# A change to a kernel

A Trainium2 kernel in raw Bass. Each change is traced through the code before it is run; then its result is given, and at the end why.

## The inputs

From the reference program:

~~~python
kernel_name = 'mk_conv_attn_hybrid_d4_conv_nchw256_r2_570b21'
~~~

The reference program's inputs, by name, type and shape:

~~~text
x: float32 [4, 128, 32, 32]
L0_conv_Wq: float32 [128, 128]
L0_conv_Wk: float32 [128, 128]
L0_conv_Wv: float32 [128, 128]
L0_conv_bq: float32 [128]
L0_conv_bk: float32 [128]
L0_conv_bv: float32 [128]
L1_conv_dw_w: float32 [3, 128, 1, 3, 3]
L1_conv_dw_b: float32 [3, 128]
L1_conv_pw_w: float32 [3, 384, 128]
L1_conv_pw_b: float32 [3, 384]
L1_conv_pos_w: float32 [3, 128, 1, 3, 3]
L1_conv_pos_b: float32 [3, 128]
L1_conv_fusion_w: float32 [128, 384]
L1_conv_fusion_b: float32 [128]
L2_attn_WQ: float32 [128, 128]
L2_attn_WK: float32 [128, 128]
L2_attn_WV: float32 [128, 128]
L2_ffn_gate_w: float32 [128, 16]
L2_ffn_gate_b: float32 [16]
L2_ffn_w1: float32 [16, 128, 256]
L2_ffn_w2: float32 [16, 128, 256]
L2_ffn_w3: float32 [16, 256, 128]
L3_attn_edge_index: int32 [2, 32768]
L3_attn_edge_attr: float32 [32768, 3]
L3_attn_Wq: float32 [128, 128]
L3_attn_bq: float32 [128]
L3_attn_Wk: float32 [128, 128]
L3_attn_bk: float32 [128]
L3_attn_Wv: float32 [128, 128]
L3_attn_bv: float32 [128]
L3_attn_Wo: float32 [128, 128]
L3_attn_bo: float32 [128]
L3_attn_We: float32 [3, 8]
L3_attn_be: float32 [8]
L3_ffn_router_w: float32 [8, 128]
L3_ffn_w1: float32 [8, 128, 128]
L3_ffn_b1: float32 [8, 128]
L3_ffn_w2: float32 [8, 128, 128]
L3_ffn_b2: float32 [8, 128]
~~~

## The kernel

This version passes the check below. Parts that the changes do not touch are left out, as marked.

~~~python
import struct
from contextlib import ExitStack
import concourse.bass as bass
from concourse import mybir
F32 = mybir.dt.float32
BF16 = mybir.dt.bfloat16
U16 = mybir.dt.uint16
U32 = mybir.dt.uint32
I32 = mybir.dt.int32
ALU = mybir.AluOpType
ACT = mybir.ActivationFunctionType
AX = mybir.AxisListType
P = 128
B, C, H, W = 4, 128, 32, 32
N = H * W
TILES = B * N // P
HEADS, HD = 8, 16
# ... lines 18 to 31 left out
        for sem in self.sems:
# ... lines 33 to 36 left out
    def __init__(self, eng, sem, base=0):
        self.eng, self.sem, self.base, self.n = eng, sem, base, 0
# ... lines 39 to 42 left out
def hold(eng, sem, value, held):
    eng.wait_ge(sem, value)
    eng.sem_inc(held, 1)
# ... lines 46 to 53 left out
        self.nc, self.ctx, self.ins = nc, ctx, ins
# ... lines 55 to 63 left out
    def sb(self, name, shape, dt, ctx=None):
        return (ctx or self.ctx).enter_context(self.nc.sbuf_tensor(name, shape, dt))
    def psum(self, name, shape, ctx):
        return ctx.enter_context(self.nc.psum_tensor(f"{name}_bank", shape, F32))
    def sem(self, name, ctx):
        return ctx.semaphore(name)
# ... lines 70 to 87 left out
def group_norm(m, name, out_of, eps=1e-5):
    nc = m.nc
    with Stage(nc) as ctx:
        sb = lambda n, s, dt=F32: m.sb(f"{name}_{n}", s, dt, ctx)
# ... lines 92 to 105 left out
        def _(act):
            act.wait_ge(ready, 2)
            act.activation(tmp[:], rstd[:], ACT.Sqrt, bias=epsb[:]).then_inc(rooted, 1)
        @block.vector
        def _(dve):
# ... lines 111 to 119 left out
            step(dve.tensor_tensor(tmp[:], mv[:, :, 0], mv[:, :, 0], ALU.mult))
            step(dve.tensor_copy(moments[:, 0, :], mv[:, :, 0]))
            dve.tensor_tensor(moments[:, 1, :], mv[:, :, 1], tmp[:], ALU.add).then_inc(ready, 1)
            dve.wait_ge(summed, 1)
            step(dve.tensor_copy(flat(gm[:]), ps[:]))
            step(dve.tensor_tensor(tmp[:], gm[:, 0, :], gm[:, 0, :], ALU.mult))
# ... lines 126 to 128 left out
            for b in range(B):
                src, dst = out_of(b)
                last = dve.tensor_scalar(dst, src, gm[:, 0, b:b + 1], rstd[:, b:b + 1], ALU.subtract, ALU.mult)
            step(last)
def token_norm(m, name, keep=None, eps=1e-5):
    nc = m.nc
    G = 4
    with Stage(nc) as ctx:
        sb = lambda n, s, dt=F32: m.sb(f"{name}_{n}", s, dt, ctx)
        xn = keep if keep is not None else sb("xn", [P, TILES, C])
# ... lines 139 to 144 left out
        def _(dve):
# ... lines 146 to 155 left out
            for t in range(TILES):
                dve.tensor_scalar(xn[:, t, :], m.tt[:, t, :], mv[:, t, 0:1], rstd[:, t:t + 1], ALU.subtract, ALU.mult).then_inc(ready, 1)
        @block.scalar
        def _(act):
            act.wait_ge(ready, 1)
            act.activation(root[:], mv[:, :, 1], ACT.Sqrt, bias=epsb[:]).then_inc(rooted, 1)
# ... lines 162 to 174 left out
def one_head_attention(m, name, wq, wk, wv, bq, bk, bv, scale, causal, routed=None):
    nc = m.nc
    T = N // P
    with Stage(nc) as ctx:
        sb = lambda n, s, dt=F32: m.sb(f"{name}_{n}", s, dt, ctx)
# ... lines 180 to 267 left out
        def _(act):
            act.wait_ge(S["loaded"], 16 * (4 if causal else 6))
            def scale_out(b, t):
# ... lines 271 to 274 left out
                act.activation(out[t % 2][:], o_ps[:, 0:C], ACT.Copy, scale=inv[:, t:t + 1]).then_inc(S["scaled"], 1)
            with act.Fori(0, B) as b:
                act.wait_ge(S["qk_made"], b + 1)
                for i, to in enumerate((q, k)):
                    if causal:
                        act.activation(to[:], s_ps[i][:], ACT.Copy).then_inc(S["qk_kept"], 1)
                    else:
                        act.activation(to[:], s_ps[i][:], ACT.Identity, bias=bqk[:, i:i + 1]).then_inc(S["qk_kept"], 1)
                for t in range(T):
# ... lines 284 to 286 left out
                    if causal:
                        act.activation(prob[t % 2][:, 0:width(t)], s_ps[t % 2][:, 0:width(t)], ACT.Exp, bias=neg[:, t:t + 1], scale=scale).then_inc(S["exped"], 1)
                    else:
                        act.activation(prob[t % 2][:], s_ps[t % 2][:], ACT.Exp, bias=neg[:, t:t + 1], accum_out=rows[:, t:t + 1]).then_inc(S["exped"], 1)
# ... lines 291 to 296 left out
        def _(dve):
            dve.wait_ge(S["loaded"], 16 * (4 if causal else 6))
            def add_turned(b, t):
                dve.wait_ge(S["out_turned"], b * T + t + 1)
                tile = at(m.xc, b)[:, t * P:(t + 1) * P]
                dve.tensor_tensor(tile, r_ps[:, 0:P], tile, ALU.add).then_inc(S["added"], 1)
            PER = T * 4 if causal else 0
            with dve.Fori(0, B) as b:
# ... lines 305 to 309 left out
                else:
                    dve.tensor_tensor(v[:], t_ps[:], bvb[:].rearrange("p (o c) -> p o c", o=1).broadcast_to((P, T, C)), ALU.add).then_inc(S["v_kept"], 1)
                def maximum(t):
                    dve.wait_ge(S["scored"], b * T + t + 1)
                    if causal:
                        step(dve.tensor_reduce(neg[:, t:t + 1], s_ps[t % 2][:], AX.X, ALU.max))
                        dve.tensor_scalar(neg[:, t:t + 1], neg[:, t:t + 1], -scale, None, ALU.mult).then_inc(S["maxed"], 1)
                    else:
                        dve.tensor_reduce(neg[:, t:t + 1], s_ps[t % 2][:], AX.X, ALU.max, negate=True).then_inc(S["maxed"], 1)
                def add_output(t):
                    dve.wait_ge(S["mixed"], b * T + t + 1)
                    tile = at(m.xc, b)[:, t * C:(t + 1) * C]
                    dve.scalar_tensor_tensor(out=tile, in0=o_ps[:, 0:C], scalar=inv[:, t:t + 1], in1=tile, op0=ALU.mult,
                                             op1=ALU.add).then_inc(S["added"], 1)
                maximum(0)
                for t in range(T):
                    if causal:
                        dve.wait_ge(S["exped"], b * T + t + 1)
                        pr, n = prob[t % 2], width(t)
                        step(dve.tensor_tensor(pr[:, n - P:n], pr[:, n - P:n], tril[:], ALU.mult))
                        dve.scalar_tensor_tensor(out=pr[:, 0:n], in0=s_ps[t % 2][:, 0:n], scalar=0.0, in1=pr[:, 0:n], op0=ALU.not_equal,
                                                 op1=ALU.mult, accum_out=rows[:, t:t + 1]).then_inc(S["masked"], 1)
# ... lines 332 to 338 left out
                    if causal:
                        dve.wait_ge(S["masked"], b * T + t + 1)
                        step(dve.tensor_scalar(inv[:, t:t + 1], rows[:, t:t + 1], 1e-9, None, ALU.add))
# ... lines 342 to 354 left out
def turn_activations(m, name, out=None):
    nc = m.nc
    G = 4
    with Stage(nc) as ctx:
# ... lines 359 to 376 left out
        if out is not None:
# ... lines 378 to 393 left out
def many_heads_attention(m, name, n, scratch, out, scale, bias_parts=None):
# ... lines 395 to 397 left out
    KB = STACK + (3 if bias_parts is not None else 0)
# ... lines 399 to 410 left out
    with Stage(nc) as ctx:
        sb = lambda nm, s, dt=F32: m.sb(f"{name}_{nm}", s, dt, ctx)
# ... lines 413 to 432 left out
        held, held_pe, held_dve, norm_step = (m.sem(f"{name}_{x}", ctx) for x in ("held", "held_pe", "held_dve", "norm"))
# ... lines 434 to 468 left out
        def _(sp):
            sp.wait_ge(cleared, 2)
            if bias_parts is not None:
                for i in range(NBUF):
                    sp.dma_start(ks[STACK:KB, i, :], bias_parts.rearrange("l h n -> l (h n)")).then_inc(biased, 16)
            def load_qk(b, s, loaded):
                for parts, dram, slots in ((qs, scratch.q, Q_PART), (ks, scratch.k, K_PART)):
                    for slot, level in enumerate(slots):
                        to, src = parts[slot * HD:(slot + 1) * HD, b % NBUF, :], dram[b, level].rearrange("(g r) n -> r g n", r=HD)
                        if s is None:
                            to = to.rearrange("r (g n) -> r g n", g=8)
                        else:
                            to, src = to[:, 4 * s * n:4 * (s + 1) * n], src[:, 4 * s:4 * (s + 1), :]
                            if parts is qs:
# ... lines 483 to 519 left out
        def _(pe):
            if bias_parts is not None:
                pe.wait_ge(biased, 16 * NBUF)
            def wait(sem, value):
                if isinstance(value, int) and value <= 0:
                    return
                if TN < P:
                    hold(pe, sem, value, held_pe)
                else:
                    pe.wait_ge(sem, value)
            def emit(b, slots):
# ... lines 531 to 574 left out
                for k in range(slots):
# ... lines 576 to 579 left out
                    if of is not None:
# ... lines 581 to 584 left out
                    if at_ % T == T - 1 and turned is not None:
                        turn_maxima(turned, at_ // T)
                    if of is not None:
                        second_pass(of, place, (2, 3))
                    of, place = behind(b, k, LAG + 1)
                    if of is not None:
# ... lines 591 to 593 left out
        def _(pool):
            for rows in (qs, ks):
                pool.memset(rows[STACK:KM, :, :].rearrange("p b n -> p (b n)").bitcast(F32), TWO_ONES).then_inc(cleared, 1)
            if not whole:
                with pool.Fori(0, B) as b:
                    for s in range(2):
                        done = 2 * b + s + 1
                        half = out[:, s, bass.ds(b, 1), :].rearrange("p o n -> p (o n)")
                        hold(pool, kept, b * CPB + (s + 1) * NH, held)
                        pool.dma_start(sums_dram, out[HD:P:SLOT, s, bass.ds(b, 1), :].rearrange("p o n -> p (o n)")).then_inc(sums_out, 16)
                        hold(pool, sums_out, (rounds + done) * 16, held)
                        pool.dma_start(spread[:], sums_dram.rearrange("h (c q) -> (h c) q", q=SUMS)).then_inc(sums_in, 16)
                        hold(pool, inverted, done, held)
                        pool.dma_start(inverse_dram.rearrange("h (c q) -> (h c) q", q=SUMS), inverse[:]).then_inc(inverse_out, 16)
                        hold(pool, inverse_out, (rounds + done) * 16, held)
                        pool.dma_start(wide[s][:], inverse_dram.rearrange("h (o n) -> h o n", o=1).broadcast_to((4, SLOT, n))).then_inc(inverse_in, 16)
                        hold(pool, inverse_in, (rounds + done) * 16, held)
                        pool.tensor_tensor(half, half, wide[s][:], ALU.mult).then_inc(divided, 1)
                        hold(pool, divided, done, held)
        @block.scalar
        def _(act):
            def emit(b, slots):
                for k in range(slots):
                    of, place = behind(b, k, LAG)
                    if of is None:
                        continue
                    group = of * SLOTS + place
                    if not isinstance(group, int) or group >= 2:
                        act.wait_ge(mixed, group - 1)
                    for j in range(4):
                        act.wait_ge(scored, 4 * group + j + 1)
                        to = prob[(4 * (group if whole else place) + j) % 8]
                        act.activation(to[:], t_ps[score_bank(of, place, j)[0]][0:TN, 0:CH], ACT.Exp, scale=scale).then_inc(exped, 1)
            over_batches(act, emit)
        @block.vector
        def _(dve):
            def emit(b, slots):
                step = Chain(dve, dve_step, b * CPB * 3)
                done = first_use(b)
                uses = [0]
                def bank():
                    dve.wait_ge(first_made, done[0] + uses[0] + 1)
                    uses[0] += 1
                    return n_ps[(done[1] + uses[0] - 1) % 2]
                def maximum(u):
                    dve.tensor_reduce(mx[:, u % UC:u % UC + 1], bank()[0:TN, 0:n], AX.X, ALU.max, negate=True).then_inc(first_used, 1)
                def rows_of(c):
                    dve.wait_ge(first_used, done[0] + uses[0])
                    split_in_three(dve, step, mparts[:], mx[:], mrest[:]).then_inc(rows_ready, 1)
                    dve.wait_ge(rows_ready, b * CPB + c + 1)
                def keep_rows(of, c):
                    ps = bank()[:].bitcast(BF16)
                    dve.tensor_copy(mrows[(of * CPB + c if whole else c) % NROW][:].rearrange("a b c -> a (b c)"), ps[0:UC, 0:3 * TN]).then_inc(first_used, 1)
                    dve.wait_ge(first_used, done[0] + uses[0])
                    dve.sem_inc(rows_made, 1)
                def keep_output(of, c):
                    s, h = c // NH, c % NH
                    dve.wait_ge(mixed, of * SLOTS + (c + 1) * T)
                    to = out[:, s, bass.ds(of, 1), h * CH:(h + 1) * CH].rearrange("p o n -> p (o n)")
                    dve.tensor_copy(to, o_ps[:, 0:CH]).then_inc(kept, 1)
                def divide(of):
                    hold(dve, kept, (of + 1) * CPB, held_dve)
                    batch = out[:, :, of, :]
                    sums = wide[0][:].rearrange("p (s n) -> p s n", s=2)
                    normed = Chain(dve, norm_step, 4 * of)
                    for s in range(2):
                        last = dve.stream_shuffle(sums[:, s], batch[:, s], [HD + r % HD for r in range(SLOT)])
                        if s == 0:
                            normed(last)
                    hold(dve, norm_step, 4 * of + 1, held_dve)
                    normed(last)
                    normed(dve.reciprocal(wide[0][:], wide[0][:]))
                    normed(dve.tensor_tensor(batch, batch, sums, ALU.mult))
                def invert(of, s):
                    dve.wait_ge(sums_in, (rounds + 2 * of + s + 1) * 16)
                    dve.reciprocal(inverse[:], spread[:]).then_inc(inverted, 1)
                for k in range(slots):
                    if not over(b):
                        for u in range(R * k, R * (k + 1)):
                            maximum(u)
                    turned, place = behind(b, k, 1)
                    if place % T == T - 1 and turned is not None:
                        keep_rows(turned, place // T)
                    if not over(b) and k % T == T - 1:
                        rows_of(k // T)
                    of, place = behind(b, k, LAG + 1)
                    if of is not None and place % T == T - 1:
                        keep_output(of, place // T)
                        if whole and place == SLOTS - 1:
                            divide(of)
                    if not whole:
                        of, place = behind(b, k, LAG + 4)
                        if of is not None and place % (NH * T) == NH * T - 1:
                            invert(of, place // (NH * T))
            over_batches(dve, emit)
def head_inputs(m, name, n, scratch, wq, wk, wv, bq, bk, bv, k_scale=1.0, padded=None, taps=None):
    nc = m.nc
    TN, CH = min(P, n), min(512, n)
    T, NC = n // TN, n // CH
    with Stage(nc) as ctx:
        sb = lambda nm, s, dt=F32: m.sb(f"{name}_{nm}", s, dt, ctx)
        src, wqk, wvp, bqk, bvp = sb("src", [P, n]), sb("wqk", [P, 2, C]), sb("wvp", [P, 8, SLOT]), sb("bqk", [P, 2]), sb("bvp", [P, 8, SLOT])
# ... lines 696 to 704 stand in the diff
        zeroed, loaded, staged, qk_made, v_made, qk_kept, taken, cast, left, split, stored = (
            m.sem(f"{name}_{z}", ctx) for z in ("zeroed", "loaded", "staged", "qk_made", "v_made", "qk_kept", "taken", "cast", "left", "split", "stored"))
        held = m.sem(f"{name}_held", ctx)
        block = ctx.enter_context(nc.Block())
        column = lambda a: a.rearrange("(c o) -> c o", o=1)
        @block.sync
        def _(sp):
            sp.dma_start(wqk[:, 0, :], wq).then_inc(loaded, 16)
            sp.dma_start(wqk[:, 1, :], wk).then_inc(loaded, 16)
            sp.dma_start(bqk[:, 0:1], column(bq)).then_inc(loaded, 16)
            sp.dma_start(bqk[:, 1:2], column(bk)).then_inc(loaded, 16)
            sp.wait_ge(zeroed, 2)
            sp.dma_start(wvp[:, :, 0:HD], wv.rearrange("c (h d) -> c h d", d=HD)).then_inc(loaded, 16)
            sp.dma_start(bvp[:, :, 0:HD], bv.rearrange("(o h d) -> o h d", o=1, d=HD).broadcast_to((P, HEADS, HD))).then_inc(loaded, 16)
            for b in range(B):
                sp.wait_ge(stored, b * 48 + 96)
                for i, dram in enumerate((scratch.q, scratch.k)):
                    sp.wait_ge(split, 2 * b + i + 1)
                    sp.dma_start(dram[b].rearrange("l p n -> p l n"), parts[i][:, b % 2, :].rearrange("p (l n) -> p l n", l=3)).then_inc(stored, 16)
                sp.wait_ge(taken, b + 2)
                sp.dma_start(scratch.v[b], v[:, b % 2, :].rearrange("p (t c) -> p t c", t=T)).then_inc(stored, 16)
            sp.wait_ge(stored, (B + 2) * 48)
        def part(b, i, level):
            return parts[i][:, bass.ds(b % 2, 1), level * n:(level + 1) * n].rearrange("p o n -> p (o n)")
        def window(b, i):
            batch = padded[:, bass.ds(b, 1), :, :].rearrange("p o y x -> p (o y) x")
            return batch[:, i // 3:i // 3 + size, i % 3:i % 3 + size]
        image = lambda t: t[:].rearrange("p (y x) -> p y x", x=size)
        @block.gpsimd
        def _(pool):
            pool.memset(wvp[:], 0.0).then_inc(zeroed, 1)
            pool.memset(bvp[:], 1.0).then_inc(zeroed, 1)
            if taps is not None:
                with pool.Fori(0, B) as b:
# ... lines 739 to 757 stand in the diff
                    act.activation(part(b, i, 0), x[i][:], ACT.Copy).then_inc(cast, 1)
# ... lines 759 to 774 stand in the diff
                cast_batch(b, True)
            cast_batch(B - 1, False)
        @block.tensor
        def _(pe):
            pe.wait_ge(loaded, 96)
            with pe.Fori(0, B) as b:
                pe.wait_ge(staged, b + 1)
                pe.wait_ge(qk_kept, 2 * b + 2)
                for i in range(2):
                    for c in range(NC):
                        pe.matmul(qk_ps[i][:, c * CH:(c + 1) * CH], wqk[:, i, :], src[:, c * CH:(c + 1) * CH], start=True, stop=True).then_inc(qk_made, 1)
                pe.wait_ge(taken, b + 1)
                for t in range(T):
                    last = pe.matmul(v_ps[0:TN, t * 256:(t + 1) * 256], src[:, t * TN:(t + 1) * TN], wvp[:].rearrange("p h d -> p (h d)"), start=True, stop=True)
                last.then_inc(v_made, 1)
        @block.vector
        def _(dve):
            dve.wait_ge(loaded, 96)
            dve.sem_inc(taken, 1)
            dve.sem_inc(stored, 96)
            def convolve(b, i):
                weight = taps[:, 0, i:i + 1]
                if i == 0:
                    dve.tensor_scalar(image(sums), window(b, 0), weight, taps[:, 0, 9:10], ALU.mult, ALU.add).then_inc(tapped, 1)
                else:
                    dve.wait_ge(tapped, b * 8 + i)
                    dve.scalar_tensor_tensor(out=image(sums if i < 8 else src), in0=window(b, i), scalar=weight, in1=image(sums), op0=ALU.mult, op1=ALU.add).then_inc(tapped if i < 8 else staged, 1)
            def split_batch(b, further):
                def taps_of_next(*which):
                    if taps is not None and further:
                        for i in which:
                            if i == 8:
                                dve.wait_ge(v_made, b + 1)
                            convolve(b + 1, i)
                if taps is not None and further:
                    dve.wait_ge(staged, b + 1)
# ... lines 811 to 820 stand in the diff
                        dve.scalar_tensor_tensor(out=x[i][:], in0=qk_ps[i][:, 0:n], scalar=bqk[:, i:i + 1], in1=pos[:], op0=ALU.add, op1=ALU.add).then_inc(qk_kept, 1)
                    else:
                        dve.tensor_scalar(x[i][:], qk_ps[i][:, 0:n], bqk[:, i:i + 1], (1.0, k_scale)[i], ALU.add, ALU.mult).then_inc(qk_kept, 1)
                    taps_of_next(5 + i)
                dve.wait_ge(stored, b * 48 + 48)
                dve.wait_ge(v_made, b + 1)
                flat_bias = bvp[0:TN].rearrange("p h d -> p (h d)").rearrange("p (o c) -> p o c", o=1).broadcast_to((TN, T, 8 * SLOT))
                to = v[:, bass.ds(b % 2, 1), :].rearrange("p o (t c) -> p (o t) c", t=T)
                dve.tensor_tensor(to, v_ps[0:TN, 0:T * 256].rearrange("p (t c) -> p t c", c=256), flat_bias, ALU.add).then_inc(taken, 1)
                for i in range(2):
                    dve.wait_ge(cast, 4 * b + 1 + i)
                    dve.tensor_tensor(rest[i][:], x[i][:], part(b, i, 0), ALU.subtract).then_inc(left, 1)
                    taps_of_next(7 + i)
                for i in range(2):
                    dve.wait_ge(cast, 4 * b + 3 + i)
                    dve.tensor_tensor(part(b, i, 2), rest[i][:], part(b, i, 1), ALU.subtract).then_inc(split, 1)
            if taps is not None:
                for i in range(9):
                    convolve(0, i)
            with dve.Fori(0, B - 1) as b:
                split_batch(b, True)
            split_batch(B - 1, False)
class Picks:
    def __init__(self, m, ctx, name, n_experts):
        self.one_hot = [m.sb(f"{name}_pick{i}", [P, TILES, n_experts], F32, ctx) for i in range(2)]
        self.weight = m.sb(f"{name}_weight", [P, TILES, 2], F32, ctx)
        self.slots = [m.sb(f"{name}_slots{i}", [P, TILES], U32, ctx) for i in range(2)]
def route(m, name, n_experts, gate, gate_bias, picks, combine=None, combineT=None):
    nc = m.nc
    E = n_experts
    with Stage(nc) as ctx:
        sb = lambda nm, s, dt=F32: m.sb(f"{name}_{nm}", s, dt, ctx)
        gw, gb, logits, iota = sb("gw", [P, E]), sb("gb", [P, E]), sb("logits", [P, TILES, E]), sb("iota", [P, E])
        top, index, indexf = sb("top", [P, TILES, 8]), sb("index", [P, TILES, 8], U32), sb("indexf", [P, TILES, 2])
        gap, odds, weight = sb("gap", [P, TILES]), sb("odds", [P, TILES]), picks.weight
        ps = m.psum(f"{name}_ps", [P, TILES, E], ctx)
        dT_ps = [m.psum(f"{name}_d{i}", [P, 512], ctx) for i in range(2)] if combineT is not None else None
        loaded, made, counted, compared, exped, combined, turned, taken, dve_step = (
            m.sem(f"{name}_{x}", ctx) for x in ("loaded", "made", "counted", "compared", "exped", "combined", "turned", "taken", "dve"))
        block = ctx.enter_context(nc.Block())
        n_loads = 2 if gate_bias is not None else 1
        @block.sync
        def _(sp):
            sp.dma_start(gw[:], gate).then_inc(loaded, 16)
            if gate_bias is not None:
                sp.dma_start(gb[:], gate_bias.rearrange("(o e) -> o e", o=1).broadcast_to((P, E))).then_inc(loaded, 16)
        @block.gpsimd
        def _(pool):
            pool.iota(iota[:], pattern=[[1, E]], base=0, channel_multiplier=0, allow_small_or_imprecise_dtypes=True).then_inc(counted, 1)
        @block.tensor
        def _(pe):
            pe.wait_ge(loaded, 16 * n_loads)
            for t in range(TILES):
                last = pe.matmul(ps[:, t, :], m.xnT[:].rearrange("p b n -> p (b n)")[:, t * P:(t + 1) * P], gw[:], start=True, stop=True)
            last.then_inc(made, 1)
            if combineT is not None:
                pe.wait_ge(combined, 1)
                for g in range(TILES // 4):
                    if g >= 2:
                        pe.wait_ge(taken, g - 1)
                    for t in range(4):
                        last = pe.transpose(dT_ps[g % 2][0:E, t * P:(t + 1) * P], combine[:, 4 * g + t, :], m.ident[:])
                    last.then_inc(turned, 1)
        @block.scalar
        def _(act):
            act.wait_ge(compared, 1)
            act.activation(odds[:], gap[:], ACT.Exp).then_inc(exped, 1)
        @block.vector
        def _(dve):
            step = Chain(dve, dve_step)
            dve.wait_ge(made, 1)
            if gate_bias is not None:
                step(dve.tensor_tensor(logits[:], ps[:], gb[:].rearrange("p (o e) -> p o e", o=1).broadcast_to((P, TILES, E)), ALU.add))
            else:
                step(dve.tensor_copy(logits[:], ps[:]))
            for t in range(TILES):
                last = dve.max(top[:, t, :], logits[:, t, :])
            step(last)
            for t in range(TILES):
                last = dve.max_index(index[:, t, :], top[:, t, :], logits[:, t, :])
# ... lines 901 to 904 left out
            step(dve.tensor_scalar(weight[:, :, 1], odds[:], 1.0, None, ALU.add))
            step(dve.reciprocal(weight[:, :, 0], weight[:, :, 1]))
            step(dve.tensor_tensor(weight[:, :, 1], weight[:, :, 0], odds[:], ALU.mult))
# ... lines 908 to 911 left out
            if combine is not None:
                for i, to in enumerate(picks.one_hot):
                    step(dve.tensor_tensor(to[:], to[:], weight[:, :, i:i + 1].broadcast_to((P, TILES, E)), ALU.mult))
                dve.tensor_tensor(combine[:], picks.one_hot[0][:], picks.one_hot[1][:], ALU.add).then_inc(combined, 1)
            if combineT is not None:
# ... lines 917 to 928 left out
def clear_routed(sp, pool, routed, zeros, zeroed, cleared):
    if pool is not None:
        pool.memset(zeros[:], 0.0).then_inc(zeroed, 1)
    if sp is not None:
# ... lines 933 to 937 left out
def edge_bias(m, name, ctx, targets, attributes, we, be, bias_parts):
# ... lines 939 to 942 left out
    sb = lambda nm, s, dt=F32: m.sb(f"{name}_{nm}", s, dt, ctx)
# ... lines 944 to 946 left out
    place, miss, best, found, index = sb("place", [P, CHUNKS, KEYS]), sb("miss", [P, CHUNKS, KEYS]), sb("best", [P, KEYS]), sb("found", [P, KEYS]), sb("index", [P, KEYS], U32)
    rows, rowsT, wb = sb("rows", [P, KEYS, 4]), sb("rowsT", [4, N]), sb("wb", [4, HEADS])
    bias, rest, parts = sb("bias", [HEADS, N]), sb("rest", [HEADS, N]), sb("parts", [HEADS, 3, N], BF16)
# ... lines 950 to 978 left out
    def vector(dve):
# ... lines 980 to 982 left out
        step(dve.tensor_scalar(c_[:], a[:], 0.0, float(N), ALU.is_lt, ALU.mult))
        step(dve.tensor_tensor(a[:], a[:], c_[:], ALU.add))
        step(dve.tensor_scalar(c_[:], a[:], 0.0, float(2 * N), ALU.is_lt, ALU.mult))
# ... lines 986 to 997 left out
        step(dve.tensor_scalar(miss[:], place[:], float(CHUNK), float(2 * EDGES), ALU.is_ge, ALU.mult))
        for i in range(CHUNKS):
            last = dve.scalar_tensor_tensor(out=place[:, i, :], in0=place[:, i, :], scalar=float(i * CHUNK), in1=miss[:, i, :], op0=ALU.add, op1=ALU.add)
# ... lines 1001 to 1007 left out
        dve.tensor_tensor(rows[:], rows[:], found[:].rearrange("p (k o) -> p k o", o=1).broadcast_to((P, KEYS, 4)), ALU.mult).then_inc(masked, 1)
# ... lines 1009 to 1011 left out
        step(dve.tensor_copy(bias[:], b_ps[0:HEADS, :]))
        split_in_three(dve, step, parts[:], bias[:], rest[:]).then_inc(split, 1)
# ... lines 1014 to 1033 left out
def dispatch_tokens(m, name, picks, routed, xn, weights, beside):
    nc = m.nc
    E = picks.one_hot[0].shape[2]
    with Stage(nc) as ctx:
        beside_sync, beside_prepare, beside_gpsimd, beside_vector, beside_tensor = beside(ctx)
        weights_loaded = m.sem(f"{name}_weights_loaded", ctx)
        sb = lambda nm, s, dt=F32: m.sb(f"{name}_{nm}", s, dt, ctx)
        before, ones = sb("before", [P, P]), sb("ones", [P, P])
# ... lines 1042 to 1075 left out
        def _(dve):
            step = Chain(dve, dve_step)
            dve.tensor_tensor(both[:], picks.one_hot[0][:], picks.one_hot[1][:], ALU.add).then_inc(ready, 1)
# ... lines 1079 to 1084 left out
            while d < TILES:
                a, b = scan[now], scan[1 - now]
                dve.tensor_copy(b[:, 0:d, :], a[:, 0:d, :])
                step(dve.tensor_tensor(b[:, d:TILES, :], a[:, d:TILES, :], a[:, 0:TILES - d, :], ALU.add))
                now, d = 1 - now, 2 * d
            base, slot = scan[now], scan[1 - now]
            step(dve.tensor_tensor(count[:], base[:, TILES - 1, :], total[:, TILES - 1, :], ALU.add))
            step(dve.tensor_scalar(tiles_i[:], count[:], float(P - 1), None, ALU.add))
# ... lines 1093 to 1096 left out
            while d < E:
                a, b = ends[now], ends[1 - now]
                dve.tensor_copy(b[:, 0:d], a[:, 0:d])
                step(dve.tensor_tensor(b[:, d:E], a[:, d:E], a[:, 0:E - d], ALU.add))
# ... lines 1101 to 1103 left out
            step(dve.tensor_scalar(start[:], start[:], float(P), None, ALU.mult))
            step(dve.tensor_tensor(slot[:], base[:], within_ps[:], ALU.add))
            step(dve.tensor_tensor(slot[:], slot[:], start[:].rearrange("p (o e) -> p o e", o=1).broadcast_to((P, TILES, E)), ALU.add))
            for i in range(2):
                step(dve.tensor_tensor(both[:], slot[:], picks.one_hot[i][:], ALU.mult))
                step(dve.tensor_reduce(slotf[:, i, :], both[:], AX.X, ALU.add))
# ... lines 1110 to 1113 left out
            step(dve.tensor_reduce(expert[:], past[:], AX.X, ALU.add))
# ... lines 1115 to 1117 left out
def routed_experts(m, name, n_experts, weights, routed):
# ... lines 1119 to 1122 left out
    with Stage(nc) as ctx:
        sb = lambda nm, s, dt=F32: m.sb(f"{name}_{nm}", s, dt, ctx)
# ... lines 1125 to 1204 left out
        def _(dve):
# ... lines 1206 to 1210 left out
            with dve.Fori(0, STEPS) as i:
                def make(j):
                    dve.wait_ge(gated, i * ST + j + 1)
                    dve.wait_ge(turned, i * ST + j + 1)
                    dve.tensor_tensor(hid[j % 2][:], gate[j % 2][:], h_ps[j % 2][:, hidden:2 * hidden], ALU.mult).then_inc(made, 1)
# ... lines 1216 to 1231 left out
def collect_tokens(m, name, picks, routed):
    nc = m.nc
    GROUP = TILES // len(m.fetched)
    with Stage(nc) as ctx:
# ... lines 1236 to 1245 left out
        def _(dve):
            for g, fetched in enumerate(m.fetched):
                dve.wait_ge(fetched, 2 * GROUP * 16)
                for i in range(2):
                    if i == 1:
                        dve.wait_ge(added, (2 * g + 1) * GROUP)
                    for t in range(g * GROUP, (g + 1) * GROUP):
                        dve.scalar_tensor_tensor(out=m.tt[:, t, :], in0=got[:, t, i, :], scalar=picks.weight[:, t, i:i + 1], in1=m.tt[:, t, :],
                                                 op0=ALU.mult, op1=ALU.add).then_inc(added, 1)
def gelu_experts(m, name, n_experts, w1, b1, w2, b2, combine, combineT, xn):
# ... lines 1256 to 1258 left out
    with Stage(nc) as ctx:
        sb = lambda nm, s, dt=F32: m.sb(f"{name}_{nm}", s, dt, ctx)
# ... lines 1261 to 1297 left out
        def _(act):
            act.wait_ge(loaded, 64)
            with act.Fori(0, GROUPS) as g:
                for e in range(E):
# ... lines 1302 to 1304 left out
                    act.activation(hid[e % 2][:], h_ps[e % 2][:], ACT.Gelu, bias=b1s[:, e:e + 1]).then_inc(made, 1)
        @block.vector
        def _(dve):
            dve.sem_inc(added, 2)
            with dve.Fori(0, GROUPS) as g:
# ... lines 1310 to 1312 left out
                dve.tensor_tensor(group, group, b_ps[:].rearrange("p (t c) -> p t c", c=C), ALU.add).then_inc(bias_added, 1)
                dve.wait_ge(bias_added, 2 * g + 1)
                dve.tensor_tensor(group, group, xn[:, bass.ds(g * TG, TG), :], ALU.add).then_inc(bias_added, 1)
                dve.wait_ge(bias_added, 2 * g + 2)
                for e in range(E):
                    dve.wait_ge(mixed, g * E + e + 1)
                    dve.wait_ge(added, 2 + g * E + e)
                    for t in range(TG):
                        tile = m.tt[:, bass.ds(g * TG + t, 1), :].rearrange("p o c -> p (o c)")
                        weight = combine[:, bass.ds(g * TG + t, 1), e:e + 1].rearrange("p o e -> p (o e)")
                        last = dve.scalar_tensor_tensor(out=tile, in0=o_ps[e % 2][:, t * P:(t + 1) * P], scalar=weight, in1=tile, op0=ALU.mult, op1=ALU.add)
# ... lines 1324 to 1330 left out
def output_projection(m, name, heads_out, wo, bo):
    nc = m.nc
    T = N // P
    with Stage(nc) as ctx:
        sb = lambda nm, s, dt=F32: m.sb(f"{name}_{nm}", s, dt, ctx)
# ... lines 1336 to 1358 left out
        def _(dve):
            dve.wait_ge(loaded, 9 * 16)
            dve.sem_inc(taken, 1)
            with dve.Fori(0, B) as b:
                dve.tensor_copy(src[:], heads_out[:, :, bass.ds(b, 1), :].rearrange("p h o n -> p (h o) n")).then_inc(staged, 1)
                dve.wait_ge(made, b + 1)
                dve.tensor_tensor(total[:], ps[:], bob[:].rearrange("p (o c) -> p o c", o=1).broadcast_to((P, T, C)), ALU.add).then_inc(taken, 1)
                dve.wait_ge(taken, b + 2)
                tokens = at(m.xc, b)
                dve.tensor_tensor(tokens, tokens, total[:].rearrange("p t c -> p (t c)"), ALU.add).then_inc(added, 1)
def pool_by_two(m, name, src, size, dst):
    nc = m.nc
    half = size // 2
    with Stage(nc) as ctx:
# ... lines 1373 to 1377 left out
        def _(dve):
            step = Chain(dve, step_sem)
            step(dve.memset(dst[:], 0.0))
            for b in range(B):
                last = dve.tensor_tensor(pair[:, b], src[:, b, 1:size + 1, 1:size + 1:2], src[:, b, 1:size + 1, 2:size + 2:2], ALU.add)
            step(last)
            for b in range(B):
                last = dve.tensor_tensor(four[:, b], pair[:, b, 0:size:2, :], pair[:, b, 1:size:2, :], ALU.add)
            step(last)
            for b in range(B):
                last = dve.tensor_scalar(dst[:, b, 1:half + 1, 1:half + 1], four[:, b], 0.25, None, ALU.mult)
            step(last)
def fuse_scales(m, name, outs, fusion_w, fusion_b):
    nc = m.nc
    with Stage(nc) as ctx:
        sb = lambda nm, s, dt=F32: m.sb(f"{name}_{nm}", s, dt, ctx)
# ... lines 1394 to 1436 left out
        def _(dve):
            dve.wait_ge(loaded, LOADED)
            dve.sem_inc(added, 1)
            def fuse_batch(b, further):
# ... lines 1441 to 1443 left out
                if further:
# ... lines 1445 to 1447 left out
                dve.scalar_tensor_tensor(out=batch, in0=ps[:], scalar=fb[:, 0:1], in1=batch, op0=ALU.add, op1=ALU.add).then_inc(added, 1)
# ... lines 1449 to 1455 left out
def scaled_attention_block(m, ins):
    nc = m.nc
    sizes = (H, H // 2, H // 4)
    with ExitStack() as outer:
        outs = [m.sb(f"scale{i}_out", [P, 2, B, s * s], F32, outer) for i, s in enumerate(sizes)]
        scratch = [HeadScratch(nc, f"scale{i}", s * s) for i, s in enumerate(sizes)]
        with Stage(nc) as ctx:
            padded = [m.sb(f"padded{i}", [P, B, s + 2, s + 2], F32, ctx) for i, s in enumerate(sizes)]
            taps = [m.sb(f"taps{i}", [P, 2, 10], F32, ctx) for i in range(3)]
            tap_loaded = m.sem("tap_loaded", ctx)
            bordered = m.sem("bordered", ctx)
            with nc.Block() as block:
                @block.sync
                def _(sp):
                    for i in range(3):
                        for j, kind in enumerate(("dw", "pos")):
                            sp.dma_start(taps[i][:, j, 0:9], ins[f"L1_conv_{kind}_w"][i].rearrange("c o y x -> c (o y x)")).then_inc(tap_loaded, 16)
                            sp.dma_start(taps[i][:, j, 9:10], ins[f"L1_conv_{kind}_b"][i].rearrange("(c o) -> c o", o=1)).then_inc(tap_loaded, 16)
# ... lines 1474 to 1482 left out
            for i, s in enumerate(sizes):
                pw, pb = ins["L1_conv_pw_w"], ins["L1_conv_pw_b"]
                head_inputs(m, f"in{i}", s * s, scratch[i], *(pw[i, :, j * C:(j + 1) * C] for j in range(3)),
                            *(pb[i, j * C:(j + 1) * C] for j in range(3)), padded=padded[i], taps=taps[i])
# ... lines 1487 to 1555 left out
~~~

## The check

Each version is built for the chip and then run in the instruction-level simulator with its race detector on. The run must end, and the outputs must be finite and agree with the reference within bounds. A version can fail by a data race, a semaphore race, a deadlock, NaN or inf, wrong values, a read of memory that it has not written, or a refusal by the build. The simulator fills memory that was never written with NaN and refuses most reads of bytes that still belong to an earlier tile.

## Change 1, to the kernel above

~~~diff
--- before.py
+++ after.py
@@ -696,9 +696,10 @@
         v = sb("values", [TN, 2, T * HEADS * SLOT])
         size = int(n ** 0.5)
         SHARED = 5
-        pos, sums = (sb(x, [P, n]) if taps is not None else None for x in ("pos", "tap_sums"))
+        OWN = 9 - SHARED
+        pos, shared, sums = (sb(x, [P, n]) if taps is not None else None for x in ("pos", "shared", "tap_sums"))
         product = [sb(f"product{i}", [P, n]) if taps is not None else None for i in range(2)]
-        tapped, pos_made, pos_added = (m.sem(f"{name}_{z}", ctx) for z in ("tapped", "pos_made", "pos_added"))
+        tapped, pos_made, shared_added, pos_added = (m.sem(f"{name}_{z}", ctx) for z in ("tapped", "pos_made", "shared_added", "pos_added"))
         x, rest, parts = [sb(f"x{i}", [P, n]) for i in range(2)], [sb(f"rest{i}", [P, n]) for i in range(2)], [sb(f"parts{i}", [P, 2, 3 * n], BF16) for i in range(2)]
         qk_ps = [m.psum(f"{name}_p{i}", [P, 1024], ctx) for i in range(2)]
         v_ps = m.psum(f"{name}_v", [P, 2048], ctx)
@@ -739,19 +740,22 @@
                     for i in range(1, SHARED):
                         hold(pool, pos_made, SHARED * b + i + 1, held)
                         if i >= 2:
-                            hold(pool, pos_added, 8 * b + i - 1, held)
-                        pool.tensor_tensor(pos[:], pos[:], product[i % 2][:], ALU.add).then_inc(pos_added, 1)
+                            hold(pool, shared_added, (SHARED - 1) * b + i - 1, held)
+                        pool.tensor_tensor(shared[:], shared[:], product[i % 2][:], ALU.add).then_inc(shared_added, 1)
         @block.scalar
         def _(act):
-            def place(b, which):
-                for i in which:
+            def place(b):
+                for i in range(SHARED):
                     if i == 0:
-                        act.activation(image(pos), window(b, 0), ACT.Identity, bias=taps[:, 1, 9:10], scale=taps[:, 1, 0:1]).then_inc(pos_made, 1)
+                        act.activation(image(shared), window(b, 0), ACT.Identity, bias=taps[:, 1, 9:10], scale=taps[:, 1, 0:1]).then_inc(pos_made, 1)
                     else:
                         if i >= 3:
-                            act.wait_ge(pos_added, 8 * b + i - 2)
+                            act.wait_ge(shared_added, (SHARED - 1) * b + i - 2)
                         act.activation(image(product[i % 2]), window(b, i), ACT.Copy, scale=taps[:, 1, i:i + 1]).then_inc(pos_made, 1)
             def cast_batch(b, further):
+                if taps is not None and further:
+                    act.wait_ge(pos_added, OWN * b + 1)
+                    place(b + 1)
                 act.wait_ge(stored, b * 48 + 48)
                 for i in range(2):
                     act.wait_ge(qk_kept, 2 * b + 3 + i)
@@ -759,16 +763,12 @@
                 if taps is None and further:
                     act.wait_ge(v_made, b + 1)
                     act.activation(src[:], at(m.xnT, b + 1), ACT.Copy).then_inc(staged, 1)
-                if taps is not None and further:
-                    place(b + 1, range(2))
                 for i in range(2):
                     act.wait_ge(left, 2 * b + i + 1)
                     act.activation(part(b, i, 1), rest[i][:], ACT.Copy).then_inc(cast, 1)
-                if taps is not None and further:
-                    place(b + 1, range(2, SHARED))
             act.sem_inc(qk_kept, 2)
             if taps is not None:
-                place(0, range(SHARED))
+                place(0)
             else:
                 act.activation(src[:], m.xnT[:, 0, :], ACT.Copy).then_inc(staged, 1)
             with act.Fori(0, B - 1) as b:
@@ -811,10 +811,13 @@
                 if taps is not None:
                     for j, i in enumerate(range(SHARED, 9)):
                         taps_of_next(j)
-                        dve.wait_ge(pos_added, 8 * b + i - 1)
-                        dve.scalar_tensor_tensor(out=image(pos), in0=window(b, i), scalar=taps[:, 1, i:i + 1], in1=image(pos), op0=ALU.mult, op1=ALU.add).then_inc(pos_added, 1)
+                        if j == 0:
+                            dve.wait_ge(shared_added, (SHARED - 1) * (b + 1))
+                        else:
+                            dve.wait_ge(pos_added, OWN * b + j)
+                        dve.scalar_tensor_tensor(out=image(pos), in0=window(b, i), scalar=taps[:, 1, i:i + 1], in1=image(shared if i == SHARED else pos), op0=ALU.mult, op1=ALU.add).then_inc(pos_added, 1)
                     taps_of_next(9 - SHARED)
-                    dve.wait_ge(pos_added, 8 * b + 8)
+                    dve.wait_ge(pos_added, OWN * (b + 1))
                 for i in range(2):
                     dve.wait_ge(qk_made, 2 * NC * b + NC * (i + 1))
                     if taps is not None:
~~~

### Trace

1. The diff by hunk.
 - Buffers and semaphores: adds `OWN = 9 - SHARED` = 4, a buffer `shared` [P, n] F32 and a semaphore `shared_added`. `pos`, `sums`, `product`, `tapped`, `pos_made` and `pos_added` stay.
 - GpSimd loop: accumulates `shared += product[i % 2]` and counts `shared_added`. Formerly it used `pos` and `pos_added`.
 - ScalarE `place(b)`: does all five taps in one call, tap 0 into `shared`, and waits on `shared_added` for i >= 3.
 - `cast_batch`: `act.wait_ge(pos_added, OWN * b + 1)` and `place(b + 1)` go to the top. The two split `place` calls go away. The prologue becomes `place(0)`.
 - VectorE: tap 5 reads `shared` and writes `pos`, and taps 6 to 8 update `pos` in place. The waits are renumbered, and the final wait is `OWN * (b + 1)`.

2. Counts per batch. ScalarE raises `pos_made` 5 times, GpSimd raises `shared_added` 4 times (i = 1..4), and VectorE raises `pos_added` 4 times (i = 5..8). Over B = 4 the totals are 20, 16 and 16. Each semaphore now has one incrementing engine, whereas `pos_added` formerly had two. The constants `SHARED * b`, `(SHARED - 1) * b` and `OWN * b` match these counts.

3. First trip, b = 0. ScalarE `place(0)`:
 - i = 0 writes `shared`, `pos_made` 1.
 - i = 1 writes `product[1]`, 2.
 - i = 2 writes `product[0]`, 3.
 - i = 3 waits `shared_added` >= 1, then rewrites `product[1]`.
 - i = 4 waits >= 2, then rewrites `product[0]`.

 GpSimd i = 1 holds for `pos_made` >= 2, adds `product[1]`, and raises `shared_added` to 1. Its i = 2 holds for 3 and for `shared_added` >= 1, i = 3 for 4 and 2, i = 4 for 5 and 3. Each product rewrite therefore follows the GpSimd read of that slot: i = 3 follows read i = 1, and i = 4 follows read i = 2. Tap 0's write of `shared` comes before `pos_made` 2 on ScalarE, a strict FIFO queue, so GpSimd's first read is covered.

4. VectorE at b = 0. For j = 0, `dve.wait_ge(shared_added, (SHARED - 1) * (b + 1))` waits for 4, which is all of GpSimd's adds. It then reads `shared`, writes `pos`, and `pos_added` is 1. For j = 1 to 3 the waits are 1, 2 and 3 and the counts become 2, 3 and 4. The last wait, `OWN * (b + 1)` = 4, precedes the `in1=pos[:]` read. Each read after write of `pos` on this engine has a semaphore wait before it, which matters because the Trainium skill's VectorE page says the DRAIN does not make a same-engine read-after-write safe.

5. Can ScalarE overwrite `shared` too early? `cast_batch(0, True)` waits `pos_added` >= 1, which only the completed tap-5 instruction of batch 0 gives. That instruction itself waited for `shared_added` 4. The tap-0 write of batch 1 is thus behind VectorE's read and all four GpSimd accesses. At b = 2 the wait is 9: batches 0 and 1 gave 8, and tap 5 of batch 2 gives the ninth. The numbering holds.

6. Products across batches. In batch b + 1, i = 1 and i = 2 rewrite `product[1]` and `product[0]` with no wait of their own. Their last readers are GpSimd's i = 3 and i = 4 of batch b. Both finish before `shared_added` = 4(b + 1), which VectorE awaits before raising `pos_added` to 4b + 1. The wait at the top of `cast_batch` carries that order to ScalarE.

7. Removed ordering for `pos`. Previously `place(b + 1, range(2))` came after ScalarE's `qk_kept` waits, which kept the `pos` rewrite behind VectorE's two reads of it. Now VectorE rewrites `pos` in batch b + 1. Is that write after read ordered beyond queue position? Between them VectorE executes `dve.wait_ge(cast, 4 * b + 1 + i)`, and ScalarE makes those casts only after `act.wait_ge(qk_kept, 2 * b + 3 + i)`. For i = 1 that is `qk_kept` 2b + 4, counting the initial 2, so both reads have completed. The old writes of `pos` are behind the wait for 4(b + 1). A completion chain exists.

8. Does ScalarE's earlier wait close a cycle? ScalarE at the top of batch b needs VectorE's tap 5 of batch b. That needs `staged` b + 1, from VectorE's own tap-8 convolution, and `shared_added` 4(b + 1), which comes from `place(b)`, already issued. Once released, `place(b + 1)` needs only GpSimd, and GpSimd needs only `pos_made` and itself. Casts follow. VectorE meanwhile waits on `qk_made` and `v_made` from the PE, whose gates are `staged`, `qk_kept` and `taken` from earlier work, then on `cast`. ScalarE reaches the cast after `qk_kept`, which VectorE raises before waiting on `cast`. No edge points back to ScalarE's unissued work.

9. Last trip. The Fori covers b = 0..2 with further=True, so place(1..3) run. `cast_batch(3, False)` skips `place`. GpSimd loops 0..3, consuming `pos_made` up to 20. VectorE `split_batch(3, False)` waits `shared_added` 16, then `pos_added` 13, 14, 15 and finally 16. All are reached.

10. `cast` and `left` are still issued in the order two level-0 casts then two level-1 casts, so the 4b + 1..4 numbering is unchanged. The tap-convolution counts on `tapped` are untouched. Reads of `window(b + 1, i)` only move earlier, and no printed line of this block writes `padded`.

11. Values: `shared` gets bias plus taps 0 to 4, then `pos` gets taps 5 to 8 once each, the same sum in the same order. `shared` is written in full by `image(shared)` before any read (size * size = n), and `pos` is written in full by tap 5 before tap 6 reads it.

12. Legality and space. GpSimd still touches SBUF only. VectorE's two SBUF inputs `window` and `shared` both start at partition 0. With taps None the three names are None; `place` is never called and the GpSimd loop is guarded. Growth is 1024 * 4 = 4096 bytes per partition at the largest size. Allocations held in the class at lines 55 to 63 are left out, so the exact total cannot be formed. The visible big ones (outs 43008, padded 25280, this stage about 85000 with `shared`), plus up to three 16 KiB activation tensors, give about 202 thousand bytes against about 212,800. That leaves room but does not prove it.

13. Weighing. No fault was found. The riskiest new access is ScalarE's early write of `shared` and the products for batch b + 1, closed by `act.wait_ge(pos_added, OWN * b + 1)` over VectorE's `shared_added` wait. The residual risk is SBUF space in unseen allocations. The version is expected to pass.

Verdict before the run: it passes the check (chance of passing: 92 in 100).

### Result

The version passed the check.

## Why change 1 passed

A near version failed with a semaphore race:

~~~text
SemaphoreRace: Pool (I-906) increments semaphore 154:in0_pos_added from 7 to 8 and is not ordered after DVE (I-16715)'s wait for it >= 6, which can be met by DVE (I-1152) (incremented it to 6) and also by this update: on hardware the wait may pass after either.
~~~

From that version to this one:

~~~diff
--- before.py
+++ after.py
@@ -697,7 +697,8 @@
         size = int(n ** 0.5)
         SHARED = 5
+        OWN = 9 - SHARED
         pos, shared, sums = (sb(x, [P, n]) if taps is not None else None for x in ("pos", "shared", "tap_sums"))
         product = [sb(f"product{i}", [P, n]) if taps is not None else None for i in range(2)]
-        tapped, pos_made, pos_added = (m.sem(f"{name}_{z}", ctx) for z in ("tapped", "pos_made", "pos_added"))
+        tapped, pos_made, shared_added, pos_added = (m.sem(f"{name}_{z}", ctx) for z in ("tapped", "pos_made", "shared_added", "pos_added"))
         x, rest, parts = [sb(f"x{i}", [P, n]) for i in range(2)], [sb(f"rest{i}", [P, n]) for i in range(2)], [sb(f"parts{i}", [P, 2, 3 * n], BF16) for i in range(2)]
         qk_ps = [m.psum(f"{name}_p{i}", [P, 1024], ctx) for i in range(2)]
@@ -740,6 +741,6 @@
                         hold(pool, pos_made, SHARED * b + i + 1, held)
                         if i >= 2:
-                            hold(pool, pos_added, 8 * b + i - 1, held)
-                        pool.tensor_tensor(shared[:], shared[:], product[i % 2][:], ALU.add).then_inc(pos_added, 1)
+                            hold(pool, shared_added, (SHARED - 1) * b + i - 1, held)
+                        pool.tensor_tensor(shared[:], shared[:], product[i % 2][:], ALU.add).then_inc(shared_added, 1)
         @block.scalar
         def _(act):
@@ -750,9 +751,9 @@
                     else:
                         if i >= 3:
-                            act.wait_ge(pos_added, 8 * b + i - 2)
+                            act.wait_ge(shared_added, (SHARED - 1) * b + i - 2)
                         act.activation(image(product[i % 2]), window(b, i), ACT.Copy, scale=taps[:, 1, i:i + 1]).then_inc(pos_made, 1)
             def cast_batch(b, further):
                 if taps is not None and further:
-                    act.wait_ge(pos_added, 8 * b + SHARED)
+                    act.wait_ge(pos_added, OWN * b + 1)
                     place(b + 1)
                 act.wait_ge(stored, b * 48 + 48)
@@ -811,8 +812,11 @@
                     for j, i in enumerate(range(SHARED, 9)):
                         taps_of_next(j)
-                        dve.wait_ge(pos_added, 8 * b + i - 1)
+                        if j == 0:
+                            dve.wait_ge(shared_added, (SHARED - 1) * (b + 1))
+                        else:
+                            dve.wait_ge(pos_added, OWN * b + j)
                         dve.scalar_tensor_tensor(out=image(pos), in0=window(b, i), scalar=taps[:, 1, i:i + 1], in1=image(shared if i == SHARED else pos), op0=ALU.mult, op1=ALU.add).then_inc(pos_added, 1)
                     taps_of_next(9 - SHARED)
-                    dve.wait_ge(pos_added, 8 * b + 8)
+                    dve.wait_ge(pos_added, OWN * (b + 1))
                 for i in range(2):
                     dve.wait_ge(qk_made, 2 * NC * b + NC * (i + 1))
~~~

The easiest break is the early release. `act.wait_ge(pos_added, OWN * b + 1)` lets `place(b + 1)` run once tap 5 of batch b is done, so GpSimd's adds for batch b + 1 overlap VectorE's taps 6 to 8 of batch b. This is safe because GpSimd ends its add with `.then_inc(shared_added, 1)`, leaving VectorE as the only incrementer of `pos_added`.

In the near version GpSimd also raised `pos_added`, and ScalarE was released at `8 * b + SHARED`, which is 5 at b = 0. VectorE's `dve.wait_ge(pos_added, 8 * b + i - 1)` for i = 7 waits for 6. Its intended source is VectorE's tap 6, "incremented it to 6". GpSimd's first add of batch 1, which waits only on `pos_made`, could supply a count as well. The message names Pool I-906 going from 7 to 8. That is this first add: the second one is held for `8 * b + i - 1`, which is 9 at b = 1 and i = 2.

The rule comes from the message: a wait must not be reachable by an increment that is ordered neither after it nor after the increments that it counted. The kernel before the change also had two incrementers, but there `place(b + 1, range(2))` stood behind ScalarE's `qk_kept` waits. VectorE raises `qk_kept` only after `dve.wait_ge(pos_added, 8 * b + 8)`.

The trace in hindsight. The forecast was right. Step 2 carries the decisive fact, "Each semaphore now has one incrementing engine", and step 5 shows that the early rewrite of `shared` follows tap 5. Step 13 names the memory access, and does not weigh that sharing `pos_added` under this early release would race. Step 12 left space open, because it guessed the activation tensors from omitted lines; the successful build settles that. The simulator's pass also settles the hang doubt of step 8 and the `pos` overwrite doubt of step 7 for the checker. Chip behaviour was not run.

To carry over. When a producer is released earlier so that its next batch overlaps a consumer's current one, list every engine that increments each semaphore the consumer still waits on. A count shared by both engines can then be met by the next batch; check for separate semaphores or a completion chain.
